# A change to a kernel

A Trainium2 kernel in raw Bass. Each change is traced through the code before it is run; then its result is given, and at the end why.

## The inputs

From the reference program:

~~~python
kernel_name = 'mk_macaron_d1_jaxref_r8_eb19ef'
_drawn_inputs = setup_inputs
def setup_inputs(seed: int=0):
    np.random.seed(seed)
    _w = jnp.asarray
    def _L0_attn_setup():
        import jax, jax.numpy as jnp
        import numpy as np
        B, T, C, H = (4, 256, 128, 16)
        D = C // H
        SCALE = float(np.sqrt(C / H))
        key = jax.random.key(seed)
        ks = jax.random.split(key, 6)
        s = 0.02
        return {'X': jax.random.normal(ks[0], (B, T, C), dtype=jnp.float32), 'Wq': jax.random.normal(ks[1], (C, C), dtype=jnp.float32) * s, 'Wk': jax.random.normal(ks[2], (C, C), dtype=jnp.float32) * s, 'Wv': jax.random.normal(ks[3], (C, C), dtype=jnp.float32) * s, 'Wo': jax.random.normal(ks[4], (C, C), dtype=jnp.float32) * s, 'bo': jax.random.normal(ks[5], (C,), dtype=jnp.float32) * s}
    _L0_attn_in = _L0_attn_setup()
    def _L0_ffn_setup():
        import jax, jax.numpy as jnp
        import numpy as np
        BLOCK = 16
        _GRID = jnp.array([0.0, 0.5, 1.0, 1.5, 2.0, 3.0, 4.0, 6.0], dtype=jnp.float32)
        _MID = jnp.array([0.25, 0.75, 1.25, 1.75, 2.5, 3.5, 5.0], dtype=jnp.float32)
        def fp4_quant_dequant(x):
            shape = x.shape
            xb = x.reshape(shape[:-1] + (shape[-1] // BLOCK, BLOCK))
            scale = jnp.max(jnp.abs(xb), axis=-1, keepdims=True) / 6.0
            scale = jnp.maximum(scale, jnp.float32(1e-12))
            xn = xb / scale
            idx = jnp.searchsorted(_MID, jnp.abs(xn))
            q = _GRID[idx] * jnp.sign(xn) * scale
            return q.reshape(shape)
        def fp4_linear(x, w):
            xq = fp4_quant_dequant(x)
            wq = fp4_quant_dequant(w)
            return jnp.einsum('bsk,nk->bsn', xq, wq)
        key = jax.random.key(seed)
        k1, k2, k3, k4 = jax.random.split(key, 4)
        H, I = (128, 352)
        x = jax.random.normal(k1, (4, 512, H), dtype=jnp.float32)
        w_gate = jax.random.normal(k2, (I, H), dtype=jnp.float32) * 0.02
        w_up = jax.random.normal(k3, (I, H), dtype=jnp.float32) * 0.02
        w_down = jax.random.normal(k4, (H, I), dtype=jnp.float32) * 0.02
        return {'x': x, 'w_gate': w_gate, 'w_up': w_up, 'w_down': w_down}
    _L0_ffn_in = _L0_ffn_setup()
    _d = {'L0_attn_X': _L0_attn_in['X'], 'L0_attn_Wq': _L0_attn_in['Wq'], 'L0_attn_Wk': _L0_attn_in['Wk'], 'L0_attn_Wv': _L0_attn_in['Wv'], 'L0_attn_Wo': _L0_attn_in['Wo'], 'L0_attn_bo': _L0_attn_in['bo'], 'L0_ffn_w_gate': _L0_ffn_in['w_gate'], 'L0_ffn_w_up': _L0_ffn_in['w_up'], 'L0_ffn_w_down': _L0_ffn_in['w_down']}
    _x0 = _d['L0_attn_X']
    _d['L0_attn_X'] = jax.random.normal(jax.random.fold_in(jax.random.key(seed), 1), (16, 256, 128), dtype=_x0.dtype)
    del _x0
    return _d
def setup_inputs(seed=0):
    import zlib
    import numpy as np
    out = dict(_drawn_inputs(seed))
    spreads = {}
    factors = {'L0_attn_Wq': 8.0,
     'L0_attn_Wk': 8.0,
     'L0_attn_Wv': 7.223,
     'L0_attn_Wo': 7.073,
     'L0_ffn_w_gate': 5.66,
     'L0_ffn_w_up': 5.501,
     'L0_ffn_w_down': 5.522}
    for name, (base, spread) in spreads.items():
        noise = np.random.default_rng([zlib.crc32(name.encode()), seed]).standard_normal(out[name].shape)
        drawn = base * np.exp(spread * noise) if base else spread * noise
        out[name] = jnp.asarray(drawn.astype(out[name].dtype))
    for name, factor in factors.items():
        out[name] = (out[name] * factor).astype(out[name].dtype)
    return out
~~~

## The kernel

This version passes the check below. Parts that the changes do not touch are left out, as marked.

~~~python
from contextlib import ExitStack
import numpy as np
import concourse.bass as bass
from concourse import mybir
F32 = mybir.dt.float32
BF16 = mybir.dt.bfloat16
I16 = mybir.dt.int16
ALU = mybir.AluOpType
ACT = mybir.ActivationFunctionType
AX_X = mybir.AxisListType.X
P = 128
T = 256
NT = T // P
H = 16
D = 8
BLOCK = 16
HG = 4
GROUPS = H // HG
CHUNKS = 3 * GROUPS
PARTS = 3
QROWS = PARTS * PARTS * D
SROWS = QROWS + PARTS
VW = 32
SLOT = VW // 2
PAIRS = GROUPS // 2
EPS = 1e-5
NEG = -1.0e30
SCALE_MIN = 1e-12
BELOW_ONE = float(np.float32(1.0) - np.float32(2.0) ** -24)
EXP_BITS = 0x4080
MAGIC_MUL, MAGIC_ADD = 48.0, 80.0
QSTEPS = 8
QEXPS = 6
FFN_LAG = {step: lag for lag, steps in enumerate((
    "lnS lnA lnE lnN",
    "xq xr",
    "xT gu0 h0 gu1 h1",
    "hq hr",
    "hT0 hT1 dn",
)) for step in steps.split()}
FFN_ORDER = "xT lnS hq lnA lnE xq gu0 xr hr h0 hT0 gu1 lnN hT1 dn h1".split()
FFN_UNROLL = 2
ATT_LAG = {step: lag for lag, steps in enumerate((
    "lnS lnA lnE",
    "lnN bias xT xTc qk c1 split c2",
    "third stack v",
    "",
    "S0 S1 S2 S3 S4 S5 S6 S7 S8 S9 S10 S11",
    "nmS nm ST0 ST1 ST2 ST3 ST4",
    "ST5 ST6 ST7 ST8 ST9 ST10 ST11 AV0 AV1 AV2 AV3 oc0 oc1",
    "oT0 oT1 n0 n1 yT yTc wo wa",
)) for step in steps.split()}
ATT_ORDER = """
nmS ST5 S0 AV0 oT0 third  ST6 lnN n0 S1  ST7 nm S2 stack  ST8 S3 AV1 bias
ST9 oc0 oT1 xT n1 S4  ST10 xTc lnS S5  ST11 lnA S6 AV2 yT  ST0 yTc lnE S7 qk
ST1 c1 S8 wo  ST2 split S9 AV3  ST3 c2 oc1 wa S10 v  ST4 S11
""".split()
ATT_UNROLL = 4
PART_TURNS = 2
OT_TURNS = 2
XT_TURNS = 2
NM_TURNS = ATT_UNROLL - 1
FFN1_END = 15
FFN_TO_ATT = [0, 1, 0, 1, 0, 1, 0, 1, 0, 1, 1, 1, 1]
ATT_TO_FFN = [0, 1, 0, 1, 0, 0, 0, 1, 0, 1, 0, 1]
assert sorted(FFN_ORDER) == sorted(FFN_LAG) and sorted(ATT_ORDER) == sorted(ATT_LAG)
ATT_BANK = {"oT0": "at0", "oT1": "at0", "yT": "at0", "wo": "at0", "nm": "at1", "xT": "at1", "qk": "at1", "v": "at1"}
ATT_BANK.update({f"S{c}": f"s{c % 3}" for c in range(CHUNKS)})
ATT_BANK.update({f"ST{c}": f"st{c % 2}" for c in range(CHUNKS)})
AV_BANK = "ot0"
SERIES = {k: (k, 0, 1) for k in ("xT", "qk", "v", "nm", "yT", "wo")}
SERIES.update({f"oT{j}": ("oT", j, NT) for j in range(NT)})
SERIES.update({f"S{c}": ("S", c, CHUNKS) for c in range(CHUNKS)})
SERIES.update({f"ST{c}": ("ST", c, CHUNKS) for c in range(CHUNKS)})
SERIES.update({f"AV{g}": ("AV", g, GROUPS) for g in range(GROUPS)})
def count(step, b):
    name, n, length = SERIES[step]
    return name, length * b + n + 1
def bank_user_before(step, it, batches):
    at = ATT_ORDER.index(step)
    users = [s for s in ATT_ORDER if ATT_BANK.get(s) == ATT_BANK[step]]
    earlier = [s for s in users if ATT_ORDER.index(s) < at][::-1]
    later = [s for s in users if ATT_ORDER.index(s) >= at][::-1]
    if not isinstance(it, int):
        s, back = (earlier[0], 0) if earlier else (later[0], 1)
        return s, it - back - ATT_LAG[s]
    for back in range(it + 1):
        for s in (earlier if back == 0 else users[::-1]):
            if 0 <= it - back - ATT_LAG[s] < batches:
                return s, it - back - ATT_LAG[s]
    return None
def first(b, n):
    return isinstance(b, int) and b < n
def wait_apart(eng, semaphore, n, passed):
    eng.wait_ge(semaphore, n)
    if not isinstance(n, int):
        eng.sem_inc(passed, 1)
class Pipeline:
    def __init__(self, order, lag, unroll, batches, steps, end=None):
        self.order, self.lag, self.unroll, self.batches, self.steps = order, lag, unroll, batches, steps
        depth = max(lag.values())
        self.start = depth + 1
        self.end = end or self.start + (batches - self.start) // unroll * unroll
        self.stop = batches + depth
    def iteration(self, it, turn):
        for name in self.order:
            b = it - self.lag[name]
            if name in self.steps and not (isinstance(it, int) and not 0 <= b < self.batches):
                self.steps[name](b, (turn - self.lag[name]) % self.unroll, it)
    def peeled(self, its):
        for it in its:
            self.iteration(it, it)
    def loop(self, eng):
        with eng.Fori(self.start, self.end - self.unroll + 1, self.unroll) as i:
            for u in range(self.unroll):
                self.iteration(i + u, self.start + u)
def all_phases(eng, ffn1, att, ffn2, done=0):
    ffn1.peeled(range(done, ffn1.start))
    ffn1.loop(eng)
    hand_over(ffn1, att, FFN_TO_ATT)
    att.loop(eng)
    hand_over(att, ffn2, ATT_TO_FFN)
    ffn2.loop(eng)
    ffn2.peeled(range(ffn2.end, ffn2.stop))
def hand_over(a, b, mix):
    at = [a.end, 0]
    for n in mix:
        (a, b)[n].peeled([at[n]])
        at[n] += 1
    assert at == [a.stop, b.start]
def macaron_kernel(nc, X, Wq, Wk, Wv, Wo, bo, Wg, Wu, Wd, out):
    NB, _, C = X.shape
    I = Wg.shape[0]
    KT = -(-I // P)
    KLAST = I - (KT - 1) * P
    SCALE = 1.0 / float(np.sqrt(C / H))
    LNSTEPS = 2 * NT + 1
    N_STORED = 3
    N_LOADED = 2
    assert C == P == H * D and X.shape[1] == T
    x_dram = X.rearrange("b (j p) c -> p b j c", p=P)
    out_dram = out.rearrange("b (j p) c -> p b j c", p=P)
    ctx = ExitStack()
    with ctx:
        def sb(name, shape, dt=F32, home=ctx):
            return home.enter_context(nc.sbuf_tensor(name, shape, dt))
        def sem(name):
            return ctx.enter_context(nc.semaphore(name))
        x_all = sb("x_all", [P, NB, NT, C])
        ident = sb("ident", [P, P])
        ident_bf = sb("ident_bf", [P, P], BF16)
        zeros_bf = sb("zeros_bf", [P, HG, P], BF16)
        causal = sb("causal", [P, HG, P], BF16)
        ones = sb("ones", [PARTS, T], BF16)
        half_power = sb("half_power", [P, NT])
        minus_one = sb("minus_one", [P, NT])
        bias2 = sb("bias2", [P, NT, C])
        wqkvo = sb("wqkvo", [P, 4, C])
        wqk = sb("wqk", [P, 2, D, H])
        wguT = sb("wguT", [P, 2, I])
        wdT = sb("wdT", [P, KT, C])
        class QuantBuffers:
            def __init__(self, n, m, turns, home=ctx):
                self.m, self.blocks = m, m // BLOCK
                self.amax, self.inv = (sb(f"{n}_{k}", [P, m // BLOCK], F32, home) for k in ("amax", "inv"))
                self.scale = sb(f"{n}_scale", [P, turns, m // BLOCK], F32, home)
                self.normed = sb(f"{n}_normed", [P, m], F32, home)
                self.odd, self.exps, self.magic, self.sum = (
                    sb(f"{n}_{k}", [P, m], BF16, home) for k in ("odd", "exps", "magic", "sum"))
                self.grid = sb(f"{n}_grid", [P, turns, m], BF16, home)
                self.out = sb(f"{n}_out", [P, turns, m], F32, home)
                self.step = sem(f"{n}_step")
                self.magic_ready = sem(f"{n}_magic_ready")
                self.ready = sem(f"{n}_ready")
        class NormBuffers:
            def __init__(self, n, turns):
                self.stats, self.mv = sb(f"{n}_stats", [P, NT, 6]), sb(f"{n}_mv", [P, NT, 2])
                self.var_eps, self.rstd = sb(f"{n}_var_eps", [P, NT]), sb(f"{n}_rstd", [P, NT])
                self.mean_neg = sb(f"{n}_mean_neg", [P, NT])
                self.out = sb(f"{n}_out", [P, turns, NT * C])
                self.shift = sb(f"{n}_shift", [P, NT])
                self.step = sem(f"{n}_step")
                self.rstd_ready = sem(f"{n}_rstd_ready")
                self.mean_neg_ready = sem(f"{n}_mean_neg_ready")
                self.shift_ready = sem(f"{n}_shift_ready")
                self.out_ready = sem(f"{n}_out_ready")
        wn = 3 * KT * P
        weights_only = ExitStack()
        w_raw = sb("w_raw", [P, wn], home=weights_only)
        wn_gu = 2 * KT * P
        wquant = QuantBuffers("w", wn_gu, 1, weights_only)
        dquant = QuantBuffers("wd", wn - wn_gu, 1, weights_only)
        weights_only.close()
        probs = sb("probs", [P, CHUNKS, 512])
        oT = sb("oT", [P, OT_TURNS, PAIRS, T])
        fln = NormBuffers("fln", 2)
        xquant = QuantBuffers("xq", NT * C, 2)
        hquant = QuantBuffers("hq", NT * I, 2)
        f_xT = sb("f_xT", [P, 2, T])
        f_silu = sb("f_silu", [P, NT, I])
        f_h = sb("f_h", [P, NT, I])
        f_hT = sb("f_hT", [P, KT, T])
        aln = NormBuffers("aln", 1)
        a_xT = sb("a_xT", [P, XT_TURNS, T])
        qk_rest = sb("qk_rest", [P, 2 * T])
        qk_parts = sb("qk_parts", [P, PART_TURNS, PARTS, 2 * T], BF16)
        q_stack = sb("q_stack", [P, ATT_UNROLL, H, T], BF16)
        k_stack = sb("k_stack", [P, ATT_UNROLL, H, T], BF16)
        v_stack = sb("v_stack", [P, ATT_UNROLL, NT, H * VW])
        nm = sb("nm", [P, NT, H])
        nm_rest = sb("nm_rest", [P, NT, H])
        nm_parts = sb("nm_parts", [P, NT, PARTS, H], BF16)
        nmT = sb("nmT", [PARTS * H, ATT_UNROLL, T], BF16)
        row_inv = sb("row_inv", [P, NT, H])
        y = sb("y", [P, NT, C])
        yT = sb("yT", [P, T])
        def v_slots(s, n):
            return v_stack[:, s:s + n].rearrange("p s j (h w) -> p (s j) h w", w=VW)[:, :, :, SLOT:VW]
        v_stack_words = v_stack[:, :, :, :].rearrange("p s j w -> p (s j w)").bitcast(BF16).rearrange("p (n w) -> p n w", w=HG * P)
        q_dram = nc.dram_tensor("q_parts", (ATT_UNROLL, PARTS, D, H, T), BF16, kind="Internal").ap()
        k_dram = nc.dram_tensor("k_parts", (ATT_UNROLL, 2 * PARTS - 1, D, H, T), BF16, kind="Internal").ap()
        banks = [ctx.enter_context(nc.psum_tensor(f"bank{i}", [P, 512], F32)) for i in range(8)]
        s0, s1, s2, st0, st1, ot0, at0, at1 = banks
        att_ps = {"s0": s0, "s1": s1, "s2": s2, "st0": st0, "st1": st1, "ot0": ot0, "at0": at0, "at1": at1}
        class FfnBanks:
            def __init__(self, gate, up, xT, hT, dn):
                self.gate, self.up, self.xT, self.hT, self.dn = gate, up, xT, hT, dn
        ffn1_ps = FfnBanks(gate=(s0, s2), up=(s1, st0), xT=st1, hT=at0, dn=ot0)
        ffn2_ps = FfnBanks(gate=(s0, at1), up=(s1, s2), xT=at1, hT=st0, dn=st1)
        X_CHUNKS = [(0, 2), (2, NB)]
        x_loaded = [sem(f"x_loaded{i}") for i in range(len(X_CHUNKS))]
        w_cleared, w_loaded, wd_loaded, wa_loaded, bias_loaded = (
            sem("w_cleared"), sem("w_loaded"), sem("wd_loaded"), sem("wa_loaded"), sem("bias_loaded"))
        v_cleared = sem("v_cleared")
        wqk_ready, consts, ones_ready, ones_stacked = sem("wqk_ready"), sem("consts"), sem("ones_ready"), sem("ones_stacked")
        wT_filled, wT_read = sem("wT_filled"), sem("wT_read")
        f_xT_filled, f_xT_read = sem("f_xT_filled"), sem("f_xT_read")
        gu_filled = [sem(f"gu{j}_filled") for j in range(NT)]
        silu_ready = [sem(f"gu{j}_silu_ready") for j in range(NT)]
        h_ready = [sem(f"gu{j}_h_ready") for j in range(NT)]
        hT_filled = [sem(f"hT{j}_filled") for j in range(NT)]
        hT_read = [sem(f"hT{j}_read") for j in range(NT)]
        dn_filled, x_ready = sem("dn_filled"), sem("x_ready")
        series = sorted({name for name, _, _ in SERIES.values()})
        filled = {k: sem(f"{k}_filled") for k in series}
        taken = {k: sem(f"{k}_taken") for k in series}
        parts1_ready, parts2_ready, parts3_ready = (
            sem("parts1_ready"), sem("parts2_ready"), sem("parts3_ready"))
        parts_stored, stacks_loaded, bias_added = sem("parts_stored"), sem("stacks_loaded"), sem("bias_added")
        nm_step, nm_loaded, masked, inv_ready = sem("nm_step"), sem("nm_loaded"), sem("masked"), sem("inv_ready")
        stored = sem("stored")
        passed_sp, passed_pool, passed_dve, passed_pe = sem("passed_sp"), sem("passed_pool"), sem("passed_dve"), sem("passed_pe")
        CONSTS = 9
        block = ctx.enter_context(nc.Block())
        @block.sync
        def _(sp):
            def load_x(n):
                lo, hi = X_CHUNKS[n]
                sp.dma_start(x_all[:, lo:hi], x_dram[:, lo:hi]).then_inc(x_loaded[n], 16)
            load_x(0)
            raw = w_raw[:, :].rearrange("p (t c) -> p t c", c=P)
            for n, w in ((0, Wg), (KT, Wu)):
                sp.dma_start(raw[:, n:n + KT - 1, :], w[0:(KT - 1) * P, :].rearrange("(t p) c -> p t c", p=P)).then_inc(w_loaded, 16)
                sp.dma_start(raw[0:KLAST, n + KT - 1, :], w[(KT - 1) * P:I, :]).then_inc(w_loaded, 16)
            sp.dma_start(w_raw[:, wn_gu:wn_gu + I], Wd).then_inc(wd_loaded, 16)
            load_x(1)
            for n, w in enumerate((Wq, Wk, Wv, Wo)):
                sp.dma_start(wqkvo[:, n, :], w).then_inc(wa_loaded, 16)
            for j in range(NT):
                sp.dma_start(bias2[:, j, :], bo.rearrange("(o c) -> o c", o=1).to_broadcast([P, C])).then_inc(bias_loaded, 16)
            words = v_stack_words.shape[2]
            sp.wait_ge(consts, 8)
            sp.dma_start(v_stack_words, zeros_bf[:, 0:HG, :].rearrange("p h k -> p (h k)").unsqueeze(1)
                         .to_broadcast([P, v_stack_words.shape[1], words])).then_inc(v_cleared, 16)
            sp.wait_ge(ones_ready, 1)
            sp.dma_start(k_stack[QROWS:SROWS, :, :, :].rearrange("p s h t -> p (s h) t"),
                         ones[:, :].unsqueeze(1).to_broadcast([PARTS, ATT_UNROLL * H, T])).then_inc(ones_stacked, 16)
            def stack(b, s, it):
                wait_apart(sp, parts3_ready, b + 1, passed_sp)
                if not first(b, 1):
                    wait_apart(sp, stacks_loaded, 16 * N_LOADED * b, passed_sp)
                for parts, first_part, n, lo in ((q_dram, 0, PARTS, 0), (k_dram, 0, PARTS, T), (k_dram, PARTS, PARTS - 1, T)):
                    sp.dma_start(parts[s, first_part:first_part + n].rearrange("i d h t -> (d h) i t"),
                                 qk_parts[:, s % PART_TURNS, 0:n, lo:lo + T]).then_inc(parts_stored, 16)
                wait_apart(sp, parts_stored, 16 * N_STORED * (b + 1), passed_sp)
                if not first(b, ATT_UNROLL):
                    wait_apart(sp, filled["ST"], CHUNKS * (b - ATT_UNROLL + 1), passed_sp)
                part = D * H * T
                for stack, parts, apart in ((q_stack, q_dram[s], 0), (k_stack, k_dram[s], part)):
                    turns = bass.AP(parts.tensor, parts.offset, [[H * T, PARTS * D], [apart, PARTS], [1, H * T]])
                    sp.dma_start(stack[0:QROWS, s], turns).then_inc(stacks_loaded, 16)
            def load_nm(b, s, it):
                wait_apart(sp, taken["nm"], b + 1, passed_sp)
                if not first(b, NM_TURNS):
                    wait_apart(sp, filled["ST"], CHUNKS * (b - NM_TURNS + 1), passed_sp)
                sp.dma_start(q_stack[QROWS:SROWS, s, :, :], nmT[:, s, :]).then_inc(nm_loaded, 16)
            att = Pipeline(ATT_ORDER, ATT_LAG, ATT_UNROLL, NB, {"stack": stack, "nm": load_nm})
            att.peeled(range(att.start))
            att.loop(sp)
            att.peeled(range(att.end, att.stop))
            with sp.Fori(0, NB, 1) as b:
                wait_apart(sp, x_ready, b + NB + 1, passed_sp)
                sp.dma_start(out_dram[:, b, :, :], x_all[:, b, :, :]).then_inc(stored, 16)
            sp.wait_ge(stored, 16 * NB)
        @block.gpsimd
        def _(pool):
            nc.gpsimd.memset(ones[:, :], 1.0).then_inc(ones_ready, 1)
            nc.gpsimd.memset(half_power[:, :], -0.5).then_inc(consts, 1)
            nc.gpsimd.memset(minus_one[:, :], -1.0).then_inc(consts, 1)
            nc.gpsimd.memset(ident[:, :], 0.0).then_inc(consts, 1)
            nc.gpsimd.memset(ident_bf[:, :], 0.0).then_inc(consts, 1)
            nc.gpsimd.memset(zeros_bf[:, :, :], 0.0).then_inc(consts, 1)
            pool.wait_ge(consts, 5)
            nc.gpsimd.affine_select(out=ident[:, :], in_=ident[:, :], compare_op=ALU.not_equal, fill=1.0,
                                    base=0, pattern=[[-1, P]], channel_multiplier=1).then_inc(consts, 1)
            nc.gpsimd.affine_select(out=ident_bf[:, :], in_=ident_bf[:, :], compare_op=ALU.not_equal, fill=1.0,
                                    base=0, pattern=[[-1, P]], channel_multiplier=1).then_inc(consts, 1)
            nc.gpsimd.affine_select(out=causal[:, :, :], in_=zeros_bf[:, :, :], compare_op=ALU.is_ge, fill=NEG,
                                    base=0, pattern=[[0, HG], [-1, P]], channel_multiplier=1).then_inc(consts, 1)
            def inverse_std(ln, n):
                pool.wait_ge(ln.step, LNSTEPS * (n + 1))
                nc.gpsimd.tensor_tensor(ln.mean_neg[:, :], ln.mv[:, :, 0], minus_one[:, :], ALU.mult).then_inc(ln.mean_neg_ready, 1)
                if not first(n, 1):
                    pool.wait_ge(ln.out_ready, NT * n)
                nc.gpsimd.tensor_tensor(ln.rstd[:, :], ln.var_eps[:, :], half_power[:, :], ALU.pow).then_inc(ln.rstd_ready, 1)
                pool.wait_ge(ln.rstd_ready, n + 1)
                pool.wait_ge(ln.mean_neg_ready, n + 1)
                nc.gpsimd.tensor_tensor(ln.shift[:, :], ln.mean_neg[:, :], ln.rstd[:, :], ALU.mult).then_inc(ln.shift_ready, 1)
            def rescale(q, n, s):
                pool.wait_ge(q.step, QSTEPS * (n + 1))
                nc.gpsimd.tensor_tensor(
                    q.out[:, s, :].rearrange("p (n k) -> p n k", k=BLOCK), q.grid[:, s, :].rearrange("p (n k) -> p n k", k=BLOCK),
                    q.scale[:, s, :].unsqueeze(2).to_broadcast([P, q.blocks, BLOCK]), ALU.mult).then_inc(q.ready, 1)
            def ffn(base, ps):
                def x_rescale(b, s, it):
                    if base or not first(b, 2):
                        pool.wait_ge(f_xT_filled, b + base - 1)
                    rescale(xquant, b + base, s)
                def h_rescale(b, s, it):
                    if base or not first(b, 2):
                        pool.wait_ge(hT_filled[NT - 1], b + base - 1)
                    rescale(hquant, b + base, s)
                steps = {"lnE": lambda b, s, it: inverse_std(fln, b + base), "xr": x_rescale, "hr": h_rescale}
                return Pipeline(FFN_ORDER, FFN_LAG, FFN_UNROLL, NB, steps, None if base else FFN1_END)
            def third_parts(b, s, it):
                pool.wait_ge(parts2_ready, b + 1)
                nc.gpsimd.tensor_tensor(qk_parts[:, s % PART_TURNS, 2, :], qk_rest[:, :], qk_parts[:, s % PART_TURNS, 1, :],
                                        ALU.subtract).then_inc(parts3_ready, 1)
            def bias(b, s, it):
                pool.wait_ge(aln.out_ready, NT * (b + 1))
                nc.gpsimd.tensor_tensor(x_all[:, b, :, :], x_all[:, b, :, :], bias2[:, :, :], ALU.add).then_inc(bias_added, 1)
            def mask(c):
                r = c % 3
                heads, stride = (2, T) if r < 2 else (HG, P)
                def f(b, s, it):
                    wait_apart(pool, taken["ST"], CHUNKS * b + c + 1, passed_pool)
                    v = probs[:, c, :].rearrange("p (h q) -> p h q", q=stride)[:, :, 0:P]
                    nc.gpsimd.affine_select(out=v, in_=v, compare_op=ALU.is_ge, fill=0.0, base=0,
                                            pattern=[[0, heads], [1, P]], channel_multiplier=-1).then_inc(masked, 1)
                return f
            ffn1, ffn2 = ffn(0, ffn1_ps), ffn(NB, ffn2_ps)
            ffn1.peeled([0, 1, 2])
            pool.wait_ge(v_cleared, 16)
            nc.gpsimd.memset(v_slots(0, ATT_UNROLL)[:, :, :, D:D + 1], 1.0).then_inc(consts, 1)
# ... lines 365 to 370 left out
            pool.wait_ge(bias_loaded, 16 * NT)
            pool_steps = {"lnE": lambda b, s, it: inverse_std(aln, b), "third": third_parts, "bias": bias}
            pool_steps.update({f"ST{c}": mask(c) for c in range(CHUNKS)})
            all_phases(pool, ffn1, Pipeline(ATT_ORDER, ATT_LAG, ATT_UNROLL, NB, pool_steps), ffn2, 3)
        @block.scalar
        def _(act):
            def norm_apply(ln, turn, n, b, out_used):
                act.wait_ge(ln.shift_ready, n + 1)
                if out_used:
                    act.wait_ge(*out_used)
                for j in range(NT):
                    nc.scalar.activation(ln.out[:, turn, C * j:C * j + C], x_all[:, b, j, :], ACT.Identity,
                                         scale=ln.rstd[:, j:j + 1], bias=ln.shift[:, j:j + 1]).then_inc(ln.out_ready, 1)
            def magic(q, n):
                act.wait_ge(q.step, QSTEPS * n + QEXPS)
                nc.scalar.activation(q.magic[:, :], q.exps[:, :], ACT.Copy, scale=MAGIC_MUL, bias=MAGIC_ADD).then_inc(q.magic_ready, 1)
            def ffn(base, ps):
                def magic_weights(b, s, it):
                    if not base and first(b, 1):
                        magic(wquant, 0)
                    elif not base and first(b, 2):
                        magic(dquant, 0)
                def x_norm(b, s, it):
                    norm_apply(fln, s, b + base, b, (xquant.step, QSTEPS * (b + base - 1)) if base or not first(b, 2) else None)
                def down(b, s, it):
                    act.wait_ge(dn_filled, b + base + 1)
                    nc.scalar.copy(x_all[:, b, :, :].rearrange("p j c -> p (j c)"), ps.dn[:, 0:NT * C]).then_inc(x_ready, 1)
                def x_copy(b, s, it):
                    act.wait_ge(f_xT_filled, b + base + 1)
                    if base or not first(b, 2):
                        act.wait_ge(gu_filled[NT - 1], b + base - 1)
                    nc.scalar.copy(f_xT[:, s, :], ps.xT[:, 0:T]).then_inc(f_xT_read, 1)
                def gate_silu(j):
                    def f(b, s, it):
                        act.wait_ge(gu_filled[j], b + base + 1)
                        if base or not first(b, 1):
                            act.wait_ge(h_ready[j], b + base)
                        nc.scalar.activation(f_silu[:, j, :], ps.gate[j][:, 0:I], ACT.Silu).then_inc(silu_ready[j], 1)
                    return f
                def h_copy(j):
                    def f(b, s, it):
                        act.wait_ge(hT_filled[j], b + base + 1)
                        if base or not first(b, 1):
                            act.wait_ge(dn_filled, b + base)
                        cols = slice(P * j, P * j + P)
                        nc.scalar.copy(f_hT[:, 0:KT - 1, cols],
                                       ps.hT[:, 0:(KT - 1) * P].rearrange("p (t c) -> p t c", c=P)).then_inc(hT_read[j], 1)
                        nc.scalar.copy(f_hT[0:KLAST, KT - 1, cols], ps.hT[0:KLAST, (KT - 1) * P:KT * P]).then_inc(hT_read[j], 1)
                    return f
                steps = {"xT": x_copy, "lnN": x_norm, "xq": magic_weights,
                         "hq": lambda b, s, it: magic(hquant, b + base), "dn": down}
                for j in range(NT):
                    steps.update({f"gu{j}": gate_silu(j), f"hT{j}": h_copy(j)})
                return Pipeline(FFN_ORDER, FFN_LAG, FFN_UNROLL, NB, steps, None if base else FFN1_END)
            def wait_filled(step, b):
                k, n = count(step, b)
                act.wait_ge(filled[k], n)
                return att_ps[ATT_BANK[step]], taken[k]
            def a_norm(b, s, it):
                norm_apply(aln, 0, b, b, (filled["xT"], b) if not first(b, 1) else None)
            def a_x_copy(b, s, it):
                ps, done = wait_filled("xT", b)
                if not first(b, XT_TURNS):
                    act.wait_ge(filled["v"], b - XT_TURNS + 1)
                nc.scalar.copy(a_xT[:, s % XT_TURNS, :], ps[:, 0:T]).then_inc(done, 1)
            def first_parts(b, s, it):
                ps, _ = wait_filled("qk", b)
                if not first(b, PART_TURNS):
                    act.wait_ge(parts_stored, 16 * N_STORED * (b - PART_TURNS + 1))
                nc.scalar.copy(qk_parts[:, s % PART_TURNS, 0, :], ps[:, :]).then_inc(parts1_ready, 1)
            def second_parts(b, s, it):
                act.wait_ge(taken["qk"], b + 1)
                nc.scalar.copy(qk_parts[:, s % PART_TURNS, 1, :], qk_rest[:, :]).then_inc(parts2_ready, 1)
            def v_copy(b, s, it):
                ps, done = wait_filled("v", b)
                if first(b, 1):
                    act.wait_ge(consts, CONSTS)
                if not first(b, ATT_UNROLL):
                    act.wait_ge(filled["AV"], GROUPS * (b - ATT_UNROLL + 1))
                nc.scalar.copy(v_slots(s, 1)[:, :, :, 0:D],
                               ps[:, 0:T].rearrange("p (j h d) -> p j h d", j=NT, d=D)).then_inc(done, 1)
            def nm_copy(b, s, it):
                ps, done = wait_filled("nm", b)
                if not first(b, NM_TURNS):
                    act.wait_ge(nm_loaded, 16 * (b - NM_TURNS + 1))
                nc.scalar.copy(nmT[:, s, :], ps[0:PARTS * H, 0:P].bitcast(BF16)).then_inc(done, 1)
            def exp(c):
                g = c // 3
                def f(b, s, it):
                    ps, done = wait_filled(f"ST{c}", b)
                    if not first(b, 1):
                        act.wait_ge(filled["AV"], GROUPS * (b - 1) + g + 1)
                    nc.scalar.activation(probs[:, c, :], ps[:, :], ACT.Exp, scale=SCALE).then_inc(done, 1)
                return f
            def o_copy(pair):
                def f(b, s, it):
                    act.wait_ge(filled["AV"], GROUPS * b + 2 * pair + 2)
                    if not first(b, OT_TURNS):
                        act.wait_ge(filled["oT"], NT * (b - OT_TURNS + 1))
                    nc.scalar.copy(oT[:, s % OT_TURNS, pair, :], att_ps[AV_BANK][:, 0:T]).then_inc(taken["AV"], 1)
                return f
            def y_copy(b, s, it):
                ps, done = wait_filled("yT", b)
                if not first(b, 1):
                    act.wait_ge(filled["wo"], b)
                nc.scalar.copy(yT[:, :], ps[:, 0:T]).then_inc(done, 1)
            ffn1, ffn2 = ffn(0, ffn1_ps), ffn(NB, ffn2_ps)
            act.wait_ge(consts, 1)
            nc.scalar.activation(f_silu[:, 0, 0:NT], half_power[:, :], ACT.Silu)
            ffn1.peeled([0, 1])
            act.wait_ge(wT_filled, 1)
            for n in range(2):
                nc.scalar.copy(wguT[:, n, :], banks[n][:, 0:I]).then_inc(wT_read, 1)
            ffn1.peeled([2, 3])
            act.wait_ge(wT_filled, 2)
            nc.scalar.mul(wdT[:, 0:KT - 1, :], banks[7][:, 0:(KT - 1) * C].rearrange("p (t c) -> p t c", c=C), 0.5).then_inc(wT_read, 1)
            nc.scalar.mul(wdT[0:KLAST, KT - 1, :], banks[7][0:KLAST, (KT - 1) * C:KT * C], 0.5).then_inc(wT_read, 1)
            steps = {"lnN": a_norm, "xTc": a_x_copy, "c1": first_parts, "c2": second_parts, "v": v_copy, "nm": nm_copy, "yTc": y_copy}
            steps.update({f"ST{c}": exp(c) for c in range(CHUNKS)})
            steps.update({f"oc{pair}": o_copy(pair) for pair in range(PAIRS)})
            all_phases(act, ffn1, Pipeline(ATT_ORDER, ATT_LAG, ATT_UNROLL, NB, steps), ffn2, 4)
        @block.vector
        def _(dve):
# ... lines 494 to 497 left out
                def wait(q, n, k):
                    dve.wait_ge(q.step, QSTEPS * n + k)
                def blocks(q, src):
                    return src.rearrange("p (n k) -> p n k", k=BLOCK)
# ... lines 502 to 524 left out
            def round_fp4(*jobs):
                for q, s, n in jobs:
                    if q is xquant:
                        dve.wait_ge(q.step, QSTEPS * n + QEXPS)
                        nc.vector.tensor_scalar(q.magic[:, :], q.exps[:, :], MAGIC_MUL, MAGIC_ADD, ALU.mult, ALU.add).then_inc(q.magic_ready, 1)
                for q, s, n in jobs:
                    dve.wait_ge(q.magic_ready, n + 1)
                    nc.vector.tensor_tensor(q.sum[:, :], q.odd[:, :], q.magic[:, :], ALU.add).then_inc(q.step, 1)
                for q, s, n in jobs:
                    dve.wait_ge(q.step, QSTEPS * n + QEXPS + 1)
                    nc.vector.tensor_tensor(q.grid[:, s, :], q.sum[:, :], q.magic[:, :], ALU.subtract).then_inc(q.step, 1)
            def norm_stats(ln, n, b):
                for j in range(NT):
                    nc.vector.bn_stats(ln.stats[:, j, :], x_all[:, b, j, :]).then_inc(ln.step, 1)
            def norm_aggregate(ln, n):
                wait_apart(dve, ln.step, LNSTEPS * n + NT, passed_dve)
                if not first(n, 1):
                    wait_apart(dve, ln.shift_ready, n, passed_dve)
                for j in range(NT):
                    nc.vector.bn_aggr(ln.mv[:, j, :], ln.stats[:, j, :]).then_inc(ln.step, 1)
            def norm_variance(ln, n):
                dve.wait_ge(ln.step, LNSTEPS * n + 2 * NT)
                nc.vector.tensor_scalar(ln.var_eps[:, :], ln.mv[:, :, 1], EPS, None, ALU.add).then_inc(ln.step, 1)
            def quantise_gate_up(x_job):
                dve.wait_ge(w_loaded, 16 * 4)
                dve.wait_ge(w_cleared, 2)
                quantise((wquant, 0, 0, w_raw[:, 0:wn_gu], None), x_job)
            def quantise_down(x_job):
                dve.wait_ge(wd_loaded, 16)
                dve.wait_ge(w_cleared, 3)
                quantise((dquant, 0, 0, w_raw[:, wn_gu:wn], None), x_job)
            def round_weights(q, x_job):
                round_fp4((q, 0, 0), x_job)
                dve.wait_ge(q.step, QSTEPS)
                nc.vector.tensor_tensor(q.out[:, 0, :].rearrange("p (n k) -> p n k", k=BLOCK),
                                        q.grid[:, 0, :].rearrange("p (n k) -> p n k", k=BLOCK),
                                        q.scale[:, 0, :].unsqueeze(2).to_broadcast([P, q.blocks, BLOCK]), ALU.mult).then_inc(q.ready, 1)
            def ffn(base, ps):
                def x_stats(b, s, it):
                    if base:
                        dve.wait_ge(taken["wo"], b + 1)
                    elif isinstance(b, int):
                        for n, (lo, hi) in enumerate(X_CHUNKS):
                            if lo == b:
                                dve.wait_ge(x_loaded[n], 16)
                    norm_stats(fln, b + base, b)
                def x_job(b, s):
                    dve.wait_ge(fln.out_ready, NT * (b + base + 1))
                    return (xquant, s, b + base, fln.out[:, s, :],
                            (xquant.ready, b + base - 1) if base or not first(b, 2) else None)
                def h_job(b, s):
                    for j in range(NT):
                        dve.wait_ge(h_ready[j], b + base + 1)
                    return (hquant, s, b + base, f_h[:, :, :].rearrange("p j i -> p (j i)"),
                            (hquant.ready, b + base - 1) if base or not first(b, 2) else None)
                ahead = FFN_LAG["hq"] - FFN_LAG["xq"]
                def quantise_x(b, s, it):
                    if not base and first(b, 1):
                        quantise_gate_up(x_job(b, s))
                    elif not base and first(b, 2):
                        quantise_down(x_job(b, s))
                    elif first(b, ahead):
                        quantise(x_job(b, s))
                def round_x(b, s, it):
                    if not base and first(b, 1):
                        round_weights(wquant, (xquant, s, b))
                    elif not base and first(b, 2):
                        round_weights(dquant, (xquant, s, b))
                    elif first(b, ahead):
                        round_fp4((xquant, s, b + base))
                def alone(b):
                    return isinstance(b, int) and b + ahead >= NB
                def quantise_both(b, s, it):
                    if alone(b):
                        quantise(h_job(b, s))
                    else:
                        quantise(h_job(b, s), x_job(b + ahead, (s + ahead) % FFN_UNROLL))
                def round_both(b, s, it):
                    if alone(b):
                        round_fp4((hquant, s, b + base))
                    else:
                        round_fp4((xquant, (s + ahead) % FFN_UNROLL, b + base + ahead), (hquant, s, b + base))
                def gate_up(j):
                    def f(b, s, it):
                        n = b + base
                        dve.wait_ge(silu_ready[j], n + 1)
                        if base or not first(b, 1):
                            dve.wait_ge(hquant.step, QSTEPS * n)
                        nc.vector.tensor_tensor(f_h[:, j, :], f_silu[:, j, :], ps.up[j][:, 0:I], ALU.mult).then_inc(h_ready[j], 1)
                    return f
                steps = {"lnS": x_stats, "lnA": lambda b, s, it: norm_aggregate(fln, b + base),
                         "lnE": lambda b, s, it: norm_variance(fln, b + base),
                         "xq": quantise_x, "xr": round_x, "hq": quantise_both, "hr": round_both}
                steps.update({f"h{j}": gate_up(j) for j in range(NT)})
                return Pipeline(FFN_ORDER, FFN_LAG, FFN_UNROLL, NB, steps, None if base else FFN1_END)
            def wait_filled(step, b):
                k, n = count(step, b)
                dve.wait_ge(filled[k], n)
                return att_ps[ATT_BANK[step]], taken[k]
            def a_stats(b, s, it):
                dve.wait_ge(x_ready, b + 1)
                norm_stats(aln, b, b)
            def rest(b, s, it):
                dve.wait_ge(parts1_ready, b + 1)
                if not first(b, 1):
                    dve.wait_ge(parts3_ready, b)
                nc.vector.tensor_tensor(qk_rest[:, :], att_ps[ATT_BANK["qk"]][:, :], qk_parts[:, s % PART_TURNS, 0, :],
                                        ALU.subtract).then_inc(taken["qk"], 1)
            def row_max(c):
                def f(b, s, it):
                    ps, done = wait_filled(f"S{c}", b)
                    if c == 0 and not first(b, 1):
                        dve.wait_ge(nm_step, 4 * (b - 1) + 2)
                    j, h0, n = (0, 4 * c, 4) if c < 4 else (1, 2 * (c - 4), 2)
                    nc.vector.tensor_reduce(nm[:, j, h0:h0 + n], ps[:, :].rearrange("p (h k) -> p h k", h=n), AX_X,
                                            ALU.max, negate=True).then_inc(done, 1)
                return f
            def split_max(b, s, it):
                dve.wait_ge(taken["S"], CHUNKS * (b + 1))
                if not first(b, 1):
                    dve.wait_ge(filled["nm"], b)
                nc.vector.tensor_copy(nm_parts[:, :, 0, :], nm[:, :, :]).then_inc(nm_step, 1)
                dve.wait_ge(nm_step, 4 * b + 1)
                nc.vector.tensor_tensor(nm_rest[:, :, :], nm[:, :, :], nm_parts[:, :, 0, :], ALU.subtract).then_inc(nm_step, 1)
                dve.wait_ge(nm_step, 4 * b + 2)
                nc.vector.tensor_copy(nm_parts[:, :, 1, :], nm_rest[:, :, :]).then_inc(nm_step, 1)
                dve.wait_ge(nm_step, 4 * b + 3)
                nc.vector.tensor_tensor(nm_parts[:, :, 2, :], nm_rest[:, :, :], nm_parts[:, :, 1, :], ALU.subtract).then_inc(nm_step, 1)
            def normalise(j):
                def f(b, s, it):
                    ps, done = wait_filled(f"oT{j}", b)
                    v = ps[:, 0:H * SLOT].rearrange("p (h w) -> p h w", w=SLOT)
                    if not first(b, 1):
                        dve.wait_ge(filled["yT"], b)
                    nc.vector.reciprocal(row_inv[:, j, :], v[:, :, D]).then_inc(inv_ready, 1)
                    dve.wait_ge(inv_ready, NT * b + j + 1)
                    nc.vector.tensor_tensor(y[:, j, :].rearrange("p (h d) -> p h d", d=D), v[:, :, 0:D],
                                            row_inv[:, j, :].unsqueeze(2).to_broadcast([P, H, D]), ALU.mult).then_inc(done, 1)
                return f
            def wo_add(b, s, it):
                ps, done = wait_filled("wo", b)
                dve.wait_ge(bias_added, b + 1)
                xb = x_all[:, b, :, :].rearrange("p j c -> p (j c)")
                nc.vector.tensor_tensor(xb, ps[:, 0:NT * C], xb, ALU.add).then_inc(done, 1)
            ffn1, ffn2 = ffn(0, ffn1_ps), ffn(NB, ffn2_ps)
            steps = {"lnS": a_stats, "lnA": lambda b, s, it: norm_aggregate(aln, b),
                     "lnE": lambda b, s, it: norm_variance(aln, b), "split": rest, "nmS": split_max, "wa": wo_add}
            steps.update({f"S{c}": row_max(c) for c in range(CHUNKS)})
            steps.update({f"n{j}": normalise(j) for j in range(NT)})
            all_phases(dve, ffn1, Pipeline(ATT_ORDER, ATT_LAG, ATT_UNROLL, NB, steps), ffn2)
        @block.tensor
        def _(pe):
# ... lines 677 to 679 left out
            for n in range(2):
                for t in range(KT):
                    rows = P if t < KT - 1 else KLAST
                    last = nc.tensor.transpose(banks[n][:, P * t:P * t + rows], wt[0:rows, KT * n + t, :], ident[0:rows, 0:rows])
            last.then_inc(wT_filled, 1)
            pe.wait_ge(wT_read, 2)
            def transpose_down():
                pe.wait_ge(dquant.ready, 1)
                wd = dquant.out[:, 0, :].rearrange("p (t c) -> p t c", c=P)
                for t in range(KT):
                    rows = P if t < KT - 1 else KLAST
                    last = nc.tensor.transpose(banks[7][0:rows, C * t:C * t + C], wd[:, t, 0:rows], ident[:, :])
                last.then_inc(wT_filled, 1)
                pe.wait_ge(wT_read, 4)
            def ffn(base, ps):
                def x_transpose(b, s, it):
                    n = b + base
# ... lines 697 to 703 left out
                    for j in range(NT):
                        last = nc.tensor.transpose(ps.xT[:, P * j:P * j + P], xquant.out[:, s, C * j:C * j + C], ident[:, :])
                    last.then_inc(f_xT_filled, 1)
                def gate_up(j):
                    def f(b, s, it):
                        n = b + base
                        if base and first(b, 1):
                            pe.wait_ge(taken["S"], CHUNKS * NB)
                        pe.wait_ge(f_xT_read, n + 1)
                        if base or not first(b, 1):
                            pe.wait_ge(h_ready[j], n)
                        x = f_xT[:, s, P * j:P * j + P]
                        nc.tensor.matmul(ps.gate[j][:, 0:I], x, wguT[:, 0, :], start=True, stop=True)
                        nc.tensor.matmul(ps.up[j][:, 0:I], x, wguT[:, 1, :], start=True, stop=True).then_inc(gu_filled[j], 1)
                    return f
                def h_transpose(j):
                    def f(b, s, it):
                        n = b + base
                        if base and first(b, 1):
                            pe.wait_ge(taken["ST"], CHUNKS * NB)
                        pe.wait_ge(hquant.ready, n + 1)
# ... lines 725 to 728 left out
                        for t in range(KT):
                            k = P if t < KT - 1 else KLAST
                            last = nc.tensor.transpose(ps.hT[0:k, P * t:P * t + P],
                                                       hquant.out[:, s, I * j + P * t:I * j + P * t + k], ident[:, :])
                        last.then_inc(hT_filled[j], 1)
                    return f
                def down(b, s, it):
                    n = b + base
                    if base or not first(b, 1):
                        pe.wait_ge(x_ready, n)
                    if base and first(b, 1):
                        pe.wait_ge(taken["ST"], CHUNKS * NB)
                    for j in range(NT):
                        pe.wait_ge(hT_read[j], 2 * (n + 1))
                        for t in range(KT):
                            k = P if t < KT - 1 else KLAST
                            last = nc.tensor.matmul(ps.dn[:, C * j:C * j + C], f_hT[0:k, t, P * j:P * j + P], wdT[0:k, t, :],
                                                    start=(t == 0), stop=False)
                        last = nc.tensor.matmul(ps.dn[:, C * j:C * j + C], ident[:, :], x_all[:, b, j, :], start=False, stop=True)
                    last.then_inc(dn_filled, 1)
                steps = {"xT": x_transpose, "dn": down}
                for j in range(NT):
                    steps.update({f"gu{j}": gate_up(j), f"hT{j}": h_transpose(j)})
                return Pipeline(FFN_ORDER, FFN_LAG, FFN_UNROLL, NB, steps, None if base else FFN1_END)
            def bank_for(step, b, it):
                user = bank_user_before(step, it, NB)
# ... lines 755 to 765 left out
            def a_x_transpose(b, s, it):
                ps, done = bank_for("xT", b, it)
                pe.wait_ge(aln.out_ready, NT * (b + 1))
                for j in range(NT):
                    last = nc.tensor.transpose(ps[:, P * j:P * j + P], aln.out[:, 0, C * j:C * j + C], ident[:, :])
                last.then_inc(done, 1)
            def qk(b, s, it):
                ps, done = bank_for("qk", b, it)
                if first(b, 1):
                    pe.wait_ge(wqk_ready, 4)
                pe.wait_ge(taken["xT"], b + 1)
                for n in range(2):
                    last = nc.tensor.matmul(ps[:, T * n:T * n + T], wqk[:, n].rearrange("c d h -> c (d h)"), a_xT[:, s % XT_TURNS, :], start=True, stop=True)
                last.then_inc(done, 1)
            def v(b, s, it):
                ps, done = bank_for("v", b, it)
                pe.wait_ge(taken["xT"], b + 1)
                for j in range(NT):
                    last = nc.tensor.matmul(ps[:, C * j:C * j + C], a_xT[:, s % XT_TURNS, P * j:P * j + P], wqkvo[:, 2, :], start=True, stop=True)
                last.then_inc(done, 1)
            def scores(c):
                j, h0, n = (0, 4 * c, 4) if c < 4 else (1, 2 * (c - 4), 2)
                keys = P * (j + 1)
                def f(b, s, it):
# ... lines 790 to 794 left out
                    for h in range(n):
                        last = nc.tensor.matmul(ps[:, keys * h:keys * h + keys], q_stack[0:QROWS, s, h0 + h, P * j:P * j + P],
                                                k_stack[0:QROWS, s, h0 + h, 0:keys], start=False, stop=(h == n - 1),
                                                skip_group_check=True)
                    last.then_inc(done, 1)
                return f
            def nm_transpose(b, s, it):
                ps, done = bank_for("nm", b, it)
                wait_apart(pe, nm_step, 4 * (b + 1), passed_pe)
                o = ps[0:PARTS * H, 0:P].bitcast(BF16)
                for j in range(NT):
                    last = nc.tensor.transpose(o[:, P * j:P * j + P], nm_parts[:, j, :, :].rearrange("p i h -> p (i h)"), ident_bf[:, :])
                last.then_inc(done, 1)
            def scores_T(c):
                g, r = c // 3, c % 3
                def f(b, s, it):
                    ps, done = bank_for(f"ST{c}", b, it)
                    if c == 0 and first(b, 1):
                        pe.wait_ge(ones_stacked, 16)
                    if c == 0:
                        pe.wait_ge(nm_loaded, 16 * (b + 1))
                    heads, k0, q0 = (range(2 * r, 2 * r + 2), 0, 0) if r < 2 else (range(HG), P, P)
                    w = T - q0
                    for n, h in enumerate(heads):
# ... lines 819 to 822 left out
            def attend(g):
                pair, half = g // 2, g % 2
                def window(s, j, i):
                    head = 2 * HG * pair + 2 * i + half
                    at = VW * head + (0 if half else SLOT)
                    return v_stack[:, s, j, at:at + VW]
                def f(b, s, it):
                    ps = att_ps[AV_BANK]
                    if half == 0:
                        if g == 0 and first(b, 1):
                            pe.wait_ge(x_ready, NB)
                        else:
                            pe.wait_ge(taken["AV"], PAIRS * b + pair)
                    if g == 0:
# ... lines 837 to 849 left out
            def o_transpose(j):
                def f(b, s, it):
                    ps, done = bank_for(f"oT{j}", b, it)
                    pe.wait_ge(taken["AV"], PAIRS * (b + 1))
                    for g in range(PAIRS):
                        last = nc.tensor.transpose(ps[:, P * g:P * g + P], oT[:, s % OT_TURNS, g, P * j:P * j + P], ident[:, :])
                    last.then_inc(done, 1)
                return f
            def y_transpose(b, s, it):
                ps, done = bank_for("yT", b, it)
                pe.wait_ge(taken["oT"], NT * (b + 1))
                for j in range(NT):
                    last = nc.tensor.transpose(ps[:, P * j:P * j + P], y[:, j, :], ident[:, :])
                last.then_inc(done, 1)
            def wo(b, s, it):
                ps, done = bank_for("wo", b, it)
                pe.wait_ge(taken["yT"], b + 1)
                for j in range(NT):
                    last = nc.tensor.matmul(ps[:, C * j:C * j + C], yT[:, P * j:P * j + P], wqkvo[:, 3, :], start=True, stop=True)
                last.then_inc(done, 1)
            steps = {"xT": a_x_transpose, "qk": qk, "v": v, "nm": nm_transpose, "yT": y_transpose, "wo": wo}
            steps.update({f"S{c}": scores(c) for c in range(CHUNKS)})
            steps.update({f"ST{c}": scores_T(c) for c in range(CHUNKS)})
            steps.update({f"AV{g}": attend(g) for g in range(GROUPS)})
            steps.update({f"oT{j}": o_transpose(j) for j in range(NT)})
            ffn1 = ffn(0, ffn1_ps)
            ffn1.peeled(range(4))
            transpose_down()
            all_phases(pe, ffn1, Pipeline(ATT_ORDER, ATT_LAG, ATT_UNROLL, NB, steps), ffn(NB, ffn2_ps), 4)
_INS = ["L0_attn_X", "L0_attn_Wq", "L0_attn_Wk", "L0_attn_Wv", "L0_attn_Wo", "L0_attn_bo",
        "L0_ffn_w_gate", "L0_ffn_w_up", "L0_ffn_w_down"]
def kernel(**inputs):
# ... lines 882 to 887 left out
    for name in _INS:
        a = _np.ascontiguousarray(inputs[name])
        arrays[f"in_{name}_dram"] = a
        args.append(nc.dram_tensor(f"in_{name}_dram", a.shape, _mybir.dt.from_np(a.dtype), kind="ExternalInput").ap())
    shape = inputs["L0_attn_X"].shape
    args.append(nc.dram_tensor("out_0_dram", shape, _mybir.dt.float32, kind="ExternalOutput").ap())
# ... lines 894 to 897 left out
~~~

## The check

Each version is built for the chip and then run in the instruction-level simulator with its race detector on. The run must end, and the outputs must be finite and agree with the reference within bounds. A version can fail by a data race, a semaphore race, a deadlock, NaN or inf, wrong values, a read of memory that it has not written, or a refusal by the build. The simulator fills memory that was never written with NaN and refuses most reads of bytes that still belong to an earlier tile.

## Change 1, to the kernel above

~~~diff
--- before.py
+++ after.py
@@ -60,8 +60,12 @@
 OT_TURNS = 2
 XT_TURNS = 2
 NM_TURNS = ATT_UNROLL - 1
-FFN1_END = 15
-FFN_TO_ATT = [0, 1, 0, 1, 0, 1, 0, 1, 0, 1, 1, 1, 1]
+FFN1_END = 13
+FFN_TO_ATT = [2, 2, 2, 2, 0, 1, 0, 1, 0, 1, 1]
+TOGETHER = """
+f.xT a.lnN f.lnS f.hq a.xT f.lnA f.lnE f.xq f.gu0 a.xTc f.xr f.hr a.v a.third a.stack f.h0 a.qk f.hT0 a.c1 f.gu1
+a.lnS f.lnN f.hT1 a.split f.dn f.h1 a.lnA a.lnE a.bias a.c2
+""".split()
 ATT_TO_FFN = [0, 1, 0, 1, 0, 0, 0, 1, 0, 1, 0, 1]
 assert sorted(FFN_ORDER) == sorted(FFN_LAG) and sorted(ATT_ORDER) == sorted(ATT_LAG)
 ATT_BANK = {"oT0": "at0", "oT1": "at0", "yT": "at0", "wo": "at0", "nm": "at1", "xT": "at1", "qk": "at1", "v": "at1"}
@@ -102,11 +106,13 @@
         self.start = depth + 1
         self.end = end or self.start + (batches - self.start) // unroll * unroll
         self.stop = batches + depth
+    def step(self, name, it, turn):
+        b = it - self.lag[name]
+        if name in self.steps and not (isinstance(it, int) and not 0 <= b < self.batches):
+            self.steps[name](b, (turn - self.lag[name]) % self.unroll, it)
     def iteration(self, it, turn):
         for name in self.order:
-            b = it - self.lag[name]
-            if name in self.steps and not (isinstance(it, int) and not 0 <= b < self.batches):
-                self.steps[name](b, (turn - self.lag[name]) % self.unroll, it)
+            self.step(name, it, turn)
     def peeled(self, its):
         for it in its:
             self.iteration(it, it)
@@ -122,11 +128,22 @@
     hand_over(att, ffn2, ATT_TO_FFN)
     ffn2.loop(eng)
     ffn2.peeled(range(ffn2.end, ffn2.stop))
+def together(ffn, att, ffn_it, att_it):
+    assert all(att_it < att.lag[name] for name in att.order if f"a.{name}" not in TOGETHER)
+    for name in TOGETHER:
+        if name[0] == "f":
+            ffn.step(name[2:], ffn_it, ffn_it)
+        else:
+            att.step(name[2:], att_it, att_it)
 def hand_over(a, b, mix):
     at = [a.end, 0]
     for n in mix:
-        (a, b)[n].peeled([at[n]])
-        at[n] += 1
+        if n < 2:
+            (a, b)[n].peeled([at[n]])
+            at[n] += 1
+        else:
+            together(a, b, *at)
+            at = [at[0] + 1, at[1] + 1]
     assert at == [a.stop, b.start]
 def macaron_kernel(nc, X, Wq, Wk, Wv, Wo, bo, Wg, Wu, Wd, out):
     NB, _, C = X.shape
~~~

### Trace

1. The diff, hunk by hunk.
   - `FFN1_END` goes from 15 to 13, and `FFN_TO_ATT` becomes `[2, 2, 2, 2, 0, 1, 0, 1, 0, 1, 1]`. These set trip counts and interleaving on the engines that call `all_phases`.
   - `TOGETHER` is new: one list of `f.` and `a.` steps in a fixed order.
   - `Pipeline.step` is factored out of `iteration`, with the same guard and the same turn.
   - `together` is new, and `hand_over` calls it for each 2. It touches the issue order of `xT`, `qk`, `v` (bank `at1`), `lnN`, `xTc`, `c1`, `split`, `c2`, `third`, `stack`, `lnS`, `lnA`, `lnE` and `bias`. No buffer, semaphore or shape changes.

2. Counts. NB is 16. `FFN_LAG` has depth 4, so start is 5 and stop is 20. The loop `Fori(5, 13 - 2 + 1, 2)` takes i = 5, 7, 9, 11 and covers iterations 5 to 12. `ATT_LAG` has eight entries with the empty one, so depth is 7, start is 8 and stop is 23. `hand_over` begins at [13, 0]. Four 2s give [17, 4]; the rest holds three 0s and four 1s, giving [20, 8]. The assertion `at == [a.stop, b.start]` holds. The second hand-over still uses only 0 and 1.

3. Does `together` lose a step? All sixteen names of `FFN_ORDER` appear with `f.`, in the order of `FFN_ORDER`. The attention names listed are lnN, xT, xTc, v, third, stack, qk, c1, lnS, split, lnA, lnE, bias and c2, which are all those of lag 0, 1 and 2. The remaining names have lag 4 or more, and `att_it` is at most 3, so the assertion `att_it < att.lag[name]` holds and nothing is dropped.

4. Turns. A peeled step uses `turn = it`, and `step` computes `(turn - lag) % unroll`, the expression that was inside `iteration`. For the FFN the loop turns are 5 and 6, and iteration 13 has the parity of 5, so the two-slot buffers keep alternating. This place is sound.

5. Is the FFN's own order disturbed? Its list is in the old order, so its waits are met in the same sequence as before. Its banks in phase one are `s0, s2, s1, st0, st1, at0, ot0`. The attention steps active at iterations 0 to 3 use only `at1`, so the two pipelines share no bank inside `together`.

6. The attention steps are not in `ATT_ORDER`'s order. There, by position, `third`, `lnN`, `stack`, `bias`, `xT`, `xTc`, `lnS`, `lnA`, `lnE`, `qk`, `c1`, `split`, `c2`, `v` follow one another. In `TOGETHER`, `v` stands before `qk`, `lnN` stands before `third`, and `bias` comes after `lnE`. Each move is checked below.

7. GpSimd: with `bias` after `lnE`, can `inverse_std(aln, n)` stall? It waits for `ln.out_ready` at `NT * n`, which `a_norm` of batch n - 1 supplies in the same iteration on ScalarE. `a_norm` needs `shift_ready` at n, from the preceding iteration's `lnE`. It does not need this iteration's `bias`, so the chain closes.

8. ScalarE: `lnN` ahead of `xT` is the direction the data needs. `norm_apply` for batch b waits for `filled["xT"]` at b, an earlier iteration's transpose, before it overwrites `aln.out`. `c1`, then `split` on VectorE, then `c2` keep their order. `third` for batch b needs `parts2_ready` at b + 1, from `c2` one iteration earlier. `rest` waits for `parts3_ready` at b, from that `third`. These edges point backwards.

9. TensorE: what does `v` ask for now? Its first line is `ps, done = bank_for("v", b, it)`, and `bank_for` begins with `user = bank_user_before(step, it, NB)`. For the order of the steps that function reads only `ATT_ORDER`, as in `at = ATT_ORDER.index(step)`, and knows nothing of `TOGETHER`. The users of `at1` in `ATT_ORDER` are nm, xT, qk, v, so for `v` the list `earlier` is qk, xT, nm.

10. By hand, attention iterations 0 to 2.
    - it = 0: every `at1` step has a negative batch and nothing is issued.
    - it = 1: `xT` and `qk` run for batch 0; `v` has batch -1 and is skipped. For `qk` the earlier user is `xT` batch 0, already issued. VectorE's `rest` brings `taken["qk"]` to 1.
    - it = 2, `xT` batch 1: the same-iteration candidate nm has batch -3. One iteration back, `v` has batch -1 and `qk` has batch 0, so the user is `("qk", 0)`, which has been taken.
    - it = 2, `v` batch 0: back = 0 and the first candidate is `qk`, batch 2 - 0 - 1 = 1, in range. The function returns `("qk", 1)`.

11. What is `v` then waiting for? `count("qk", 1)` is `("qk", 2)`, so the release of that user is `taken["qk"]` at 2. The body of `bank_for` after the lookup is partly left out, so its exact wait line is not visible. The lookup names the bank's preceding user, and no printed line in `v` itself protects the bank from it.

12. Who raises `taken["qk"]` to 2? Only `rest` for batch 1. It waits for `parts1_ready` at 2, which `first_parts` gives after `filled["qk"]` reaches 2. That increment is attached to the last matmul of `qk` batch 1. In `TOGETHER` that step is `a.qk`, after `a.v` on the same TensorE stream: `... a.xTc f.xr f.hr a.v a.third a.stack f.h0 a.qk`.

13. Could TensorE issue `qk` past the blocked `v`? The Trainium skill's TensorE page says that MATMULs stay in program order and that only LDWEIGHTS is pulled ahead. A semaphore wait placed before `v` in the stream also holds what follows it. So `v` batch 0 waits on VectorE, VectorE on ScalarE, ScalarE on `qk` batch 1, and `qk` batch 1 stands behind `v`. No other increment of `taken["qk"]` exists to break the ring, so this does not depend on timing.

14. Correction to the scope: the passing order is free of this because `qk` precedes `v` in `ATT_ORDER` and the lookup agrees with the issue order. In the new prologue they disagree from iteration 2. Iteration 3 would repeat it with `("qk", 2)` for `v` batch 1. There, `xT` at it = 3 would also name `v` batch 0 as the last user although `qk` batch 1 was issued later, but that point is not reached.

15. Remaining place: SyncE uses `att.peeled(range(att.start))` unchanged, so its stack order is untouched. It would only starve behind the stalled parts.

16. Weighing. Counts, turns, the FFN and the other attention edges close. The bank chain for `at1` does not: `v` at attention iteration 2 depends on a later instruction of its own engine, on every schedule. The one reservation is the unseen remainder of `bank_for`. The forecast is a deadlock, met in the third `together` call (FFN iteration 15, attention iteration 2).

Verdict before the run: it deadlocks (chance of passing: 5 in 100).

### Result

The version deadlocked.

~~~text
DeadlockException: Deadlock detected!
simulate(): machine quiescent with 7 timeline(s) still parked — deadlock:
  Core 0: ACT waits for PE, PE waits for DVE, DVE waits for ACT.
  The program has branches, so an instruction said to be still to come may never run.
  Core 0: ACT is stuck at I-1530 (EventSemaphore, just before kernel.py:467): v_filled (Sem156) is 0 and must be >= 1. PE I-5326 (Matmult, kernel.py:801) would add 1, but comes 2 instructions after I-5324, where PE is stuck; 11 more instructions would add to it.
  Core 0: PE is stuck at I-5324 (EventSemaphore, just before kernel.py:801): qk_taken (Sem165) is 1 and must be >= 2. DVE I-3456 (TensorTensor, kernel.py:648) would add 1, but comes 1 instruction after I-3455, where DVE is stuck; 10 more instructions would add to it.
  Core 0: DVE is stuck at I-3455 (EventSemaphore, just before kernel.py:648): parts1_ready (Sem170) is 1 and must be >= 2. ACT I-1537 (TensorCopy, kernel.py:457) would add 1, but comes 5 instructions after I-1530, where ACT is stuck; 10 more instructions would add to it.
  Core 0: PL is stuck at I-497 (TensorTensor, kernel.py:339): aln_step (Sem117) is 12 and must be >= 15. DVE I-3462 (BNStatsAggregate, kernel.py:561) would add 1, but comes 5 instructions after I-3455, where DVE is stuck; 47 more instructions would add to it.
  Core 0: SP is stuck at I-77 (EventSemaphore, just before kernel.py:300): parts3_ready (Sem172) is 1 and must be >= 2. PL I-512 (TensorTensor, kernel.py:364) would add 1, but comes 9 instructions after I-497, where PL is stuck; 10 more instructions would add to it.
~~~

## Trying a fix

Steps 10 to 13 found this fault: v batch 0 is I-5324, holding `qk_taken` at 1 of 2; `rest` is I-3455, holding `parts1_ready` at 1 of 2. ACT's `v_filled` wait closes the ring. Moving `a.v` behind `a.c2` makes `TOGETHER` agree with `ATT_ORDER`.

~~~diff
--- before.py
+++ after.py
@@ -64,6 +64,6 @@
 FFN_TO_ATT = [2, 2, 2, 2, 0, 1, 0, 1, 0, 1, 1]
 TOGETHER = """
-f.xT a.lnN f.lnS f.hq a.xT f.lnA f.lnE f.xq f.gu0 a.xTc f.xr f.hr a.v a.third a.stack f.h0 a.qk f.hT0 a.c1 f.gu1
-a.lnS f.lnN f.hT1 a.split f.dn f.h1 a.lnA a.lnE a.bias a.c2
+f.xT a.lnN f.lnS f.hq a.xT f.lnA f.lnE f.xq f.gu0 a.xTc f.xr f.hr a.third a.stack f.h0 a.qk f.hT0 a.c1 f.gu1
+a.lnS f.lnN f.hT1 a.split f.dn f.h1 a.lnA a.lnE a.bias a.c2 a.v
 """.split()
 ATT_TO_FFN = [0, 1, 0, 1, 0, 0, 0, 1, 0, 1, 0, 1]
~~~

With `qk`, `c1` and `split` issued before `v`, the release that `v` names comes from earlier instructions, and the next `xT` correctly names the latest `v`. No count changes. The remaining risk is attention iteration 4, now issued after FFN iteration 17 instead of 19: the score banks' first-use waits are left out, so a second stall or race could show. Passing is more likely than not. Chance of passing: 75 in 100.

The patched version passed the check.

The run confirms that moving `a.v` removes the ring, and no second stall or race showed in the order after the prologue; the patched version was not run on a chip. It cures the fault, giving up only `v`'s early place. Both uses of "holding" are wrong: `v` waits for `qk_taken`, which `rest` raises, and `rest` waits for `parts1_ready`, whose `first_parts` is held behind `v_copy`. The agreement with `ATT_ORDER` covers the users of bank `at1`, not the whole list: `bias` on GpSimd and `split` on VectorE still stand elsewhere.

## Why change 1 failed

The rule comes from the code: a wait computed from one order of a bank's users needs a stream that issues those users in that order. Before the change every attention step was issued through `ATT_ORDER`, the list that `bank_user_before` reads, so the user it named always came earlier on TensorE.

A chip would hang as well (not run): the Trainium skill's page on debugging hangs lists unsatisfiable semaphore waits as a cause.

The trace in hindsight. Steps 10 to 13 decided it. The result settles step 11's doubt over the left-out part of `bank_for`: PE did wait for the release that the lookup names.

Step 1 wrongly counts `stack` among the steps whose issue order `together` touches: only SP has that step, and SP does not call `together`, as step 15 finds. Step 8 is false in "`rest` waits for `parts3_ready` at b, from that `third`", after speaking of `third` for batch b: b increments mean `third` of batch b - 1, in the same iteration.

The ring in steps 12 and 13 holds in the code, but ACT parked sooner, at `v_copy`; the trace missed that `a.v` also moved ahead of `a.c1` on that stream. So "Each move is checked below" in step 6 and "the other attention edges close" in step 16 are false. The move of `split` ahead of `lnA` on VectorE went unchecked too, and step 7 leaves out `inverse_std`'s first wait, for `ln.step`, where the run shows GpSimd parked behind the stalled `rest`.

To carry over. When a change issues steps in a new order, check every helper that computes waits from the old order list: for each shared bank, run the lookup for every iteration issued in the new order and confirm that the user it names is the last one issued before the waiter on that engine's stream, and that the steps releasing it do not stand behind the waiter, or behind a step on another engine that needs the waiter's result.
